# A change to a kernel

A Trainium2 kernel in raw Bass. Each change is traced through the code before it is run; then its result is given, and at the end why.

## The inputs

From the reference program:

~~~python
kernel_name = 'mk_lm_tower_d1_tok_ids512_r4_56e98f'
~~~

The reference program's inputs, by name, type and shape:

~~~text
x: int32 [128, 128]
L0_tok_conv_w: float32 [128, 8000, 3]
L0_attn_ln_g: float32 [128]
L0_attn_ln_b: float32 [128]
L0_attn_Wh: float32 [128, 512]
L0_attn_bh: float32 [512]
L0_attn_Wqk: float32 [128, 128]
L0_attn_bqk: float32 [128]
L0_attn_gamma: float32 [2, 128]
L0_attn_beta: float32 [2, 128]
L0_attn_Wo: float32 [256, 128]
L0_attn_bo: float32 [128]
L0_ffn_ln1_g: float32 [128]
L0_ffn_ln1_b: float32 [128]
L0_ffn_wq: float32 [128, 128]
L0_ffn_wk: float32 [128, 128]
L0_ffn_wv: float32 [128, 128]
L0_ffn_wo: float32 [128, 128]
L0_ffn_ln2_g: float32 [128]
L0_ffn_ln2_b: float32 [128]
L0_ffn_wr: float32 [128, 64]
L0_ffn_w1: float32 [64, 128, 512]
L0_ffn_b1: float32 [64, 512]
L0_ffn_w2: float32 [64, 512, 128]
L0_ffn_b2: float32 [64, 128]
~~~

## The kernel

This version passes the check below. Parts that the changes do not touch are left out, as marked.

~~~python
from contextlib import ExitStack
import numpy as np
import concourse.bass as bass
from concourse import mybir
F32 = mybir.dt.float32
BF16 = mybir.dt.bfloat16
I32 = mybir.dt.int32
U32 = mybir.dt.uint32
ALU = mybir.AluOpType
ACT = mybir.ActivationFunctionType
AX = mybir.AxisListType.X
P = 128
VOCAB = 8000
TAPS = 3
SEQS = 128
G = 4
GROUPS = SEQS // G
N = G * P
HEADS = 8
DH = P // HEADS
E = 64
FF = 512
FC = FF // P
TOKENS = SEQS * P
CAP = 2 * (TOKENS * 2 // E)
SLOTS = E * CAP
ROW = 132
EPS = 1e-5
BACK_PART = 2048
BACK_PARTS = TOKENS * 2 // BACK_PART
NOWHERE = 1 << 24
(C_LNG, C_LNB, C_BQK, C_GA0, C_GA1, C_BE0, C_BE1, C_BG0, C_BG1,
 C_L1G, C_L1B, C_L2G, C_L2B) = range(13)
NVEC = 13
def after(eng, sem, value):
    if not isinstance(value, int) or value > 0:
        eng.wait_ge(sem, value)
def pipelined(eng, body, lag, pairs_from=2):
    for i in range(2 * pairs_from):
        body(i, i // 2, i % 2, lambda l, i=i: 0 <= i - l)
    with eng.Fori(pairs_from, GROUPS // 2) as pair:
        for parity in range(2):
            body(pair * 2 + parity, pair, parity, lambda l: True)
    for i in range(GROUPS, GROUPS + lag):
        body(i, i // 2, i % 2, lambda l, i=i: i - l < GROUPS)
def settle(eng, s):
    eng.sem_inc(s.settled, 1)
class Shared:
    pass
def constants(nc, ctx, s, ins):
    def sb(name, shape, dt=F32):
        return ctx.enter_context(nc.sbuf_tensor(name, shape, dt))
# ... lines 53 to 56 left out
    s.counts = sb("counts", [1, E], I32)
    s.expo = sb("expo", [P, 2 * G])
    const_ready = s.const_ready = ctx.enter_context(nc.semaphore("const_ready"))
    s.settled = ctx.enter_context(nc.semaphore("settled"))
    vec_loaded = ctx.enter_context(nc.semaphore("vec_loaded"))
    with nc.Block() as block:
        @block.sync
        def _(sp):
            sp.dma_start(s.vec[:], ins["vecs"]).then_inc(vec_loaded, 16)
            sp.wait_ge(vec_loaded, 16)
        @block.gpsimd
        def _(pool):
            nc.gpsimd.memset(s.ident[:], 1.0).then_inc(const_ready, 1)
            nc.gpsimd.memset(s.expo[:], -0.5).then_inc(const_ready, 1)
            pool.wait_ge(const_ready, 2)
            nc.gpsimd.affine_select(out=s.ident[:], in_=s.ident[:], compare_op=ALU.is_equal, fill=0.0,
                                    base=0, pattern=[[-1, P]], channel_multiplier=1).then_inc(const_ready, 1)
            pool.wait_ge(const_ready, 3)
def phase1(nc, s, ins):
    with ExitStack() as ctx:
        def sb(name, shape, dt=F32):
            return ctx.enter_context(nc.sbuf_tensor("a_" + name, shape, dt))
        def sem(name):
            return ctx.enter_context(nc.semaphore("a_" + name))
# ... lines 81 to 109 left out
        bank = [ctx.enter_context(nc.psum_tensor(f"a_bank{i}", [P, 512], F32)) for i in range(8)]
# ... lines 111 to 121 left out
        LOADS = 6
        PAIR0 = 3
        with nc.Block() as block:
# ... lines 125 to 139 left out
            def _(pool):
# ... lines 141 to 147 left out
                def body(i, pair, par, on):
                    if on(0):
# ... lines 150 to 155 left out
                        for t in range(G):
                            nc.gpsimd.indirect_dma_start(
                                emb[par][:, t, :], None, ins["table"],
                                bass.IndirectOffsetOnAxis(ap=idx[par][:, t:t + 1], axis=0),
                                bounds_check=VOCAB - 1, oob_is_err=False).then_inc(emb_in[par], 16)
                    if on(1):
                        g, b = i - 1, 1 - par
                        pool.wait_ge(mv_done, G * g + G)
                        after(pool, n_done, g - 1)
                        settle(pool, s)
                        nc.gpsimd.tensor_scalar(ve[:, 0, :], mv[b][:, :, 1], EPS, None, ALU.add).then_inc(ve_done, 1)
                        nc.gpsimd.tensor_scalar(ve[:, 1, :], mv[b][:, :, 1], 1.0 + EPS, EPS * EPS,
                                                ALU.mult, ALU.add).then_inc(ve_done, 1)
                        pool.wait_ge(ve_done, 2 * g + 2)
                        settle(pool, s)
# ... lines 171 to 177 left out
                        nc.gpsimd.tensor_tensor(s.h[:, bass.ds(g * G, G), :], u[:], hb[:],
                                                ALU.add).then_inc(hu_done, 1)
                pipelined(pool, body, 1)
            @block.tensor
            def _(pe):
                pe.wait_ge(loaded, 16 * LOADS)
                pe.wait_ge(shift_made, 4)
                def body(i, pair, par, on):
# ... lines 186 to 204 left out
                    if on(2):
                        pe.wait_ge(nt_done, g + 1)
                        after(pe, vb_done, 2 * g)
                        nc.tensor.matmul(b_x[:], wqk[:], nt[b][:], start=True, stop=True).then_inc(z_ps, 1)
                        nc.tensor.matmul(b_y[:], wh[:, 2 * P:3 * P], nt[b][:], start=True, stop=True).then_inc(g_ps, 1)
                    if on(3):
                        pe.wait_ge(qk_done, 2 * w + 2)
# ... lines 212 to 216 left out
                    if on(2):
                        pe.wait_ge(z_done, g + 1)
                        nc.tensor.matmul(b_x[:], wh[:, 3 * P:4 * P], nt[b][:], start=True, stop=True).then_inc(g_ps, 1)
                    if on(4):
                        pe.wait_ge(vg_done, 2 * x + 2)
# ... lines 222 to 235 left out
                    if on(0):
# ... lines 237 to 239 left out
                        nc.tensor.matmul(b_conv[:], up[:], emb[par][:, :, 2 * P:3 * P], start=False,
                                         stop=True).then_inc(conv_done, 1)
                pipelined(pe, body, 4, PAIR0)
            @block.scalar
# ... lines 244 to 268 left out
            def _(dve):
# ... lines 270 to 273 left out
                def body(i, pair, par, on):
# ... lines 275 to 277 left out
                    if on(2):
                        dve.wait_ge(nt_ps, g + 1)
                        after(dve, v_ps, 2 * (g - 1))
                        nc.vector.tensor_scalar(nt[b][:], b_n[:], s.vec[:, C_LNG:C_LNG + 1], s.vec[:, C_LNB:C_LNB + 1],
                                                ALU.mult, ALU.add).then_inc(nt_done, 1)
                    if on(4):
                        after(dve, o_ps, x)
# ... lines 285 to 287 left out
                    if on(2):
                        dve.wait_ge(z_done, g + 1)
                        after(dve, sim_ps, g - 1)
                        for dst, ga, be in ((q, C_GA0, C_BE0), (k, C_GA1, C_BE1)):
                            nc.vector.tensor_scalar(dst[b][:], z[b][:], s.vec[:, ga:ga + 1], s.vec[:, be:be + 1],
                                                    ALU.mult, ALU.add).then_inc(qk_done, 1)
                    if on(3):
                        dve.wait_ge(sim_ps, w + 1)
                        after(dve, at_done, w)
                        nc.vector.tensor_scalar(r[:], b_s[:], 0.0, 1.0 / P, ALU.max, ALU.mult).then_inc(r_done, 1)
                    if on(1):
# ... lines 299 to 310 left out
                        nc.vector.tensor_tensor(hb[:], h0[d][:], bo[:].rearrange("p (t n) -> p t n", t=1).to_broadcast([P, G, P]),
                                                ALU.add).then_inc(hb_done, 1)
                    if on(4):
                        dve.wait_ge(o_ps, x + 1)
                        dve.wait_ge(hu_done, x + 1)
                        hs = s.h[:, bass.ds(x * G, G), :]
                        nc.vector.tensor_tensor(hs, b_o[:].rearrange("p (t n) -> p t n", t=G), hs,
                                                ALU.add).then_inc(h1_done, 1)
                    if on(2):
                        for half, bk in enumerate((b_y, b_x)):
                            dve.wait_ge(v_ps, 2 * g + 1 + half)
                            after(dve, v_done, 2 * (g - 1) + 1 + half)
                            nc.vector.tensor_tensor(
                                vpre[:, 2 * half:2 * half + 2, :], bk[:].rearrange("p (j n) -> p j n", j=2),
                                bv[:].rearrange("p (j n) -> p j n", j=1).to_broadcast([P, 2, 2 * P]),
                                ALU.add).then_inc(vb_done, 1)
                    if on(0):
                        dve.wait_ge(conv_done, i + 1)
                        after(dve, n_done, i - 1)
                        after(dve, hb_done, i - 1)
                        nc.vector.tensor_tensor(h0[par][:], b_conv[:].rearrange("p (t n) -> p t n", t=G),
                                                emb[par][:, :, P:2 * P], ALU.add).then_inc(h0_done, 1)
                        dve.wait_ge(h0_done, i + 1)
                        after(dve, mv_done, G * i)
# ... lines 335 to 342 left out
def quads(eng, body, lag, first=3):
    for i in range(4 * first):
        body(i, i // 4, i % 4, lambda l, i=i: 0 <= i - l)
    with eng.Fori(first, GROUPS // 4) as quad:
        for ph in range(4):
            body(quad * 4 + ph, quad, ph, lambda l: True)
    for i in range(GROUPS, GROUPS + lag):
        body(i, i // 4, i % 4, lambda l, i=i: i - l < GROUPS)
def phase2(nc, s, ins):
    with ExitStack() as ctx:
        def sb(name, shape, dt=F32):
            return ctx.enter_context(nc.sbuf_tensor("b_" + name, shape, dt))
        def several(name, shape, dt=F32, count=2):
            return [sb(f"{name}{i}", shape, dt) for i in range(count)]
        def sem(name):
            return ctx.enter_context(nc.semaphore("b_" + name))
        def bank(name, cols=512):
            return ctx.enter_context(nc.psum_tensor("b_" + name, [P, cols], F32))
# ... lines 361 to 364 left out
        lane32 = sb("lane32", [P, 1], I32)
        lane_f = sb("lane_f", [P, 1])
        side = sb("side", [P, 4])
        iota_e = sb("iota_e", [P, E], I32)
        iota_f = sb("iota_f", [P, E])
        payload = sb("payload", [P, SEQS, 2], I32)
        before_f = sb("before_f", [P, P])
        before = sb("before", [P, P], BF16)
        ones = sb("ones", [P, P], BF16)
        one_row = sb("one_row", [1, P])
        bn = sb("bn", [P, G, 6])
        mv = several("mv", [P, G, 2])
        ve = sb("ve", [P, 2, G])
        nm = sb("nm", [P, G])
        rs = several("rs", [P, 4, G])
        n = several("n", [P, G, P])
        nn = several("nn", [P, G, P], count=4)
        xt = sb("xt", [P, N])
        q = several("q", [P, N])
# ... lines 384 to 396 left out
        nm2 = sb("nm2", [P, G])
        rs2 = several("rs2", [P, 2, G])
        rows = several("rows", [P, G, 2, ROW], count=4)
        x2t = sb("x2t", [P, N])
        lg = sb("lg", [P, G, E])
        top = sb("top", [P, G, 8])
        topi = sb("topi", [P, G, 8], U32)
        ixf = sb("ixf", [P, G, 2])
        oh = sb("oh", [P, G * 2, E], BF16)
        base = sb("base", [1, E])
        pm = sb("pm", [P, G * 2, E])
        pos = sb("pos", [P, G * 2])
        slot = sb("slot", [P, G * 2])
        sidx = several("sidx", [P, G * 2], I32)
        gap = sb("gap", [P, SEQS])
        far = sb("far", [P, SEQS * 2])
        egap = sb("egap", [P, SEQS])
        kept = sb("kept", [P, SEQS, 2])
        gsum = sb("gsum", [P, SEQS])
        p_s = bank("s", 2048)
        p_v, p_m, b_x, b_y = bank("v"), bank("m"), bank("x"), bank("y")
        loaded, made, sided, filled = sem("loaded"), sem("made"), sem("sided"), sem("filled")
        bn_done, mv_done, ve_done, pow_done, rs_done = sem("bn"), sem("mv"), sem("ve"), sem("pow"), sem("rs")
        n_done, nn_done, nt_ps, xt_done = sem("n"), sem("nn"), sem("nt_ps"), sem("xt")
        q_ps, q_done, k_ps, k_done, v_ps, v_done = (sem(x) for x in ("q_ps", "q", "k_ps", "k", "v_ps", "v"))
        s_ps, mx_done, mt_ps, qa_done, st_ps, ex_done = (sem(x) for x in ("s_ps", "mx", "mt_ps", "qa", "st_ps", "ex"))
        pv_ps, u_done, ta_ps, rd_done, att_done = (sem(x) for x in ("pv_ps", "u", "ta_ps", "rd", "att"))
        at_ps, at_done, wo_ps, xa_done, sum_done = (sem(x) for x in ("at_ps", "at", "wo_ps", "xa", "sum"))
        bn2_done, mv2_done, ve2_done, pow2_done, rs2_done = (sem(x) for x in ("bn2", "mv2", "ve2", "pow2", "rs2"))
        n2_done, rows_done, x2_ps, x2_done, lg_ps, lg_done = (
            sem(x) for x in ("n2", "rows", "x2_ps", "x2", "lg_ps", "lg"))
        top_done, topi_done, ixf_done, gap_done, oh_done = (sem(x) for x in ("top", "topi", "ixf", "gap", "oh"))
        cum_ps, pm_done, pos_done, spot_done, slot_done = (sem(x) for x in ("cum_ps", "pm", "pos", "spot", "slot"))
        egap_done, gate_done, counted, zeros_made, zeroed = (
            sem(x) for x in ("egap", "gate", "counted", "zeros_made", "zeroed"))
        scattered = [sem(f"scattered{i}") for i in range(4)]
        LOADS = 5
        LAG = 8
        SCATTERS = 2 * G
        M_EVEN, M_ODD, ONE_EVEN, ONE_ODD = range(4)
        def pair_cols(r, half):
            return slice(r * 512 + half * 256, r * 512 + half * 256 + 256)
        with nc.Block() as block:
            @block.sync
            def _(sp):
                for dst, src in ((wq, "wq"), (wk, "wk"), (wv, "wv"), (wo, "wo"), (wr, "wr")):
                    sp.dma_start(dst[:], ins[src]).then_inc(loaded, 16)
                sp.wait_ge(loaded, 16 * LOADS)
                sp.wait_ge(zeros_made, 1)
                with sp.Fori(0, BACK_PARTS) as part:
                    sp.wait_ge(wo_ps, (part + 1) * (GROUPS // BACK_PARTS))
                    sp.dma_start(ins["back_parts"][bass.ds(part * P, P)], zeros[:]).then_inc(zeroed, 16)
                sp.wait_ge(zeroed, 16 * BACK_PARTS)
            @block.gpsimd
            def _(pool):
                made_n = [0]
                def make(ins_):
                    ins_.then_inc(made, 1)
                    made_n[0] += 1
                nc_g = nc.gpsimd
                make(nc_g.iota(lane[:], pattern=[[1, 1]], base=0, channel_multiplier=1))
                make(nc_g.memset(before_f[:], 1.0))
                make(nc_g.memset(ones[:], 1.0))
                make(nc_g.memset(one_row[:], 1.0))
                make(nc_g.iota(iota_e[:], pattern=[[1, E]], base=0, channel_multiplier=0))
                make(nc_g.iota(payload[:].rearrange("p s k -> p (s k)"), pattern=[[2 * P, SEQS], [1, 2]], base=0,
                               channel_multiplier=2))
                for b in range(4):
                    make(nc_g.memset(rows[b][:], 0.0))
                for b in range(2):
                    make(nc_g.memset(vone[b][:], 1.0))
                make(nc_g.memset(mxp[:], 0.0))
                make(nc_g.memset(base[:], 0.0))
# ... lines 470 to 477 left out
                def body(i, quad, ph, on):
# ... lines 479 to 481 left out
                    if on(8):
                        pool.wait_ge(slot_done, z + 1)
                        pool.wait_ge(rows_done, 2 * z + 2)
                        settle(pool, s)
                        for t in range(G):
                            for kk in range(2):
                                nc_g.indirect_dma_start(
                                    ins["slots"],
                                    bass.IndirectOffsetOnAxis(ap=sidx[d8 % 2][:, 2 * t + kk:2 * t + kk + 1], axis=0),
                                    rows[d8][:, t, kk, :], None, bounds_check=SLOTS - 1,
                                    oob_is_err=False).then_inc(scattered[d8], 16)
                    if on(6):
                        pool.wait_ge(n2_done, r + 1)
                        settle(pool, s)
                        nc_g.tensor_copy(rows[d6][:, :, 1, 0:P], rows[d6][:, :, 0, 0:P]).then_inc(rows_done, 1)
                        nc_g.tensor_copy(rows[d6][:, :, :, P:P + 1].bitcast(I32).rearrange("p t k a -> p t (k a)"),
                                         payload[:, bass.ds(r * G, G), :]).then_inc(rows_done, 1)
                    if on(0):
# ... lines 500 to 504 left out
                        settle(pool, s)
                        nc_g.tensor_scalar(ve[:, 0, :], mv[b][:, :, 1], EPS, None, ALU.add).then_inc(ve_done, 1)
                        nc_g.tensor_scalar(ve[:, 1, :], mv[b][:, :, 1], 1.0 + EPS, EPS * EPS,
                                           ALU.mult, ALU.add).then_inc(ve_done, 1)
                        nc_g.tensor_scalar(nm[:], mv[b][:, :, 0], -1.0, None, ALU.mult).then_inc(ve_done, 1)
                        pool.wait_ge(ve_done, 3 * i + 3)
                        settle(pool, s)
# ... lines 512 to 518 left out
                    if on(5):
                        pool.wait_ge(xa_done, f + 1)
                        settle(pool, s)
                        hs = s.h[:, bass.ds(f * G, G), :]
                        nc_g.tensor_tensor(hs, xa[c5][:], hs, ALU.add).then_inc(sum_done, 1)
                        pool.wait_ge(mv2_done, G * f + G)
                        after(pool, rs2_done, f)
                        after(pool, n2_done, f - 1)
                        settle(pool, s)
                        nc_g.tensor_scalar(ve2[:], mv2[c5][:, :, 1], EPS, None, ALU.add).then_inc(ve2_done, 1)
                        nc_g.tensor_scalar(nm2[:], mv2[c5][:, :, 0], -1.0, None, ALU.mult).then_inc(ve2_done, 1)
                        pool.wait_ge(ve2_done, 2 * f + 2)
                        settle(pool, s)
                        nc_g.tensor_tensor(rs2[c5][:, 0, :], ve2[:], s.expo[:, 0:G], ALU.pow).then_inc(pow2_done, 1)
                        pool.wait_ge(pow2_done, f + 1)
                        settle(pool, s)
                        nc_g.tensor_tensor(rs2[c5][:, 1, :], rs2[c5][:, 0, :], nm2[:], ALU.mult).then_inc(rs2_done, 1)
                quads(pool, body, LAG)
                for b in range(4):
                    pool.wait_ge(scattered[b], 16 * SCATTERS * (GROUPS // 4))
            @block.tensor
            def _(pe):
                pe.wait_ge(loaded, 16 * LOADS)
                pe.wait_ge(made, s.made2)
                def body(i, quad, ph, on):
# ... lines 544 to 549 left out
                    def scores(h):
                        pair = 2 * w + h
                        pe.wait_ge(q_done, w + 1)
                        pe.wait_ge(k_done, 2 * w + 2)
                        after(pe, ex_done, pair - 1)
                        for half in range(2):
                            t = 2 * h + half
                            for r4 in range(4):
                                lane4 = slice(32 * r4, 32 * r4 + 32)
                                last = nc.tensor.matmul(p_s[:, pair_cols(r4, half)], q[c][lane4, t * P:(t + 1) * P],
                                                        kp[c][lane4, :, t * P:(t + 1) * P], start=True, stop=True)
                        last.then_inc(s_ps, 1)
                    def turned_scores(grp, buf, h, newest):
                        pair = 2 * grp + h
                        pe.wait_ge(mx_done, newest)
                        pe.wait_ge(qa_done, pair + 1)
                        for half in range(2):
                            t = 2 * h + half
                            for eo in range(2):
                                for r4 in range(4):
                                    lane4 = slice(32 * r4, 32 * r4 + 32)
                                    at = r4 * 512 + (2 * half + eo) * P
                                    last = nc.tensor.matmul(p_s[:, at:at + P], kp[buf][lane4, eo, t * P:(t + 1) * P],
                                                            qa[h][lane4, 2 * half + eo, :], start=True, stop=True)
                        last.then_inc(st_ps, 1)
                    def turn_max(h):
                        pair = 2 * w + h
                        pe.wait_ge(mx_done, pair + 1)
                        after(pe, att_done, pair - 2)
                        for k4 in range(4):
                            at = k4 * P + 16 * (k4 % 2)
                            last = nc.tensor.transpose(p_m[:, k4 * P:(k4 + 1) * P], mxp[:, at:at + P], s.ident[:])
                        last.then_inc(mt_ps, 1)
                    def weigh(h):
                        pair = 2 * x + h
                        pe.wait_ge(ex_done, pair + 1)
                        pe.wait_ge(v_done, x + 1)
                        after(pe, u_done, pair)
                        for half in range(2):
                            for eo in range(2):
                                k4 = 2 * half + eo
                                for r4 in range(4):
                                    last = nc.tensor.matmul(p_v[32 * r4:32 * r4 + 32, k4 * P:(k4 + 1) * P],
                                                            vone[d][:, 2 * h + half, 2 * r4 + eo, :], et[h][:, r4, k4, :],
                                                            start=True, stop=True)
                        last.then_inc(pv_ps, 1)
                    def turn_out(h):
                        pair = 2 * x + h
                        pe.wait_ge(u_done, pair + 1)
                        if on(3):
                            pe.wait_ge(qa_done, pair + 3)
                        else:
                            after(pe, att_done, pair)
                        for k4 in range(4):
                            last = nc.tensor.transpose(p_m[:, k4 * P:(k4 + 1) * P], uu[h][:, k4 * P:(k4 + 1) * P], s.ident[:])
                        last.then_inc(ta_ps, 1)
# ... lines 606 to 612 left out
                        last.then_inc(nt_ps, 1)
                    if on(5):
                        pe.wait_ge(att_done, 2 * f + 2)
                        after(pe, lg_done, r)
                        for t in range(G):
                            last = nc.tensor.transpose(b_y[:, t * P:(t + 1) * P], att[e][:, t, :], s.ident[:])
                        last.then_inc(at_ps, 1)
                    if on(4):
                        if on(7):
                            pe.wait_ge(pm_done, 2 * o)
                        weigh(0)
                        turned_scores(x, d, 1, 2 * x + 3 if on(3) else 2 * x + 2)
                    if on(3):
                        turn_max(0)
                    if on(5):
                        pe.wait_ge(at_done, f + 1)
                        for t in range(G):
                            last = nc.tensor.matmul(b_y[:, t * P:(t + 1) * P], att_t[:, t * P:(t + 1) * P], wo[:],
                                                    start=True, stop=True)
                        last.then_inc(wo_ps, 1)
                    if on(2):
                        pe.wait_ge(xt_done, g + 1)
                        nc.tensor.matmul(b_x[:], wq[:], xt[:], start=True, stop=True).then_inc(q_ps, 1)
                    if on(4):
                        turn_out(0)
                    if on(3):
                        scores(1)
                    if on(7):
                        pe.wait_ge(oh_done, o + 1)
                        after(pe, pm_done, 2 * o)
                        if on(4):
                            pe.wait_ge(u_done, 2 * x + 1)
                        by_rank = oh[:].rearrange("p (t k) e -> p k t e", k=2)
                        for kk in range(2):
                            nc.tensor.matmul(p_v[:, 0:G * E], before[:], by_rank[:, kk], start=(kk == 0), stop=False,
                                             skip_group_check=True)
                        for t in range(G):
                            for kk in range(2):
                                nc.tensor.matmul(
                                    p_v[:, (t + 1) * E:(G + 1) * E].rearrange("p (t e) -> p t e", e=E), ones[:],
                                    by_rank[:, kk, t:t + 1, :].to_broadcast([P, G - t, E]), start=False, stop=False,
                                    skip_group_check=True)
                        nc.tensor.matmul(p_v[:, 0:(G + 1) * E].rearrange("p (t e) -> p t e", e=E), one_row[:],
                                         base[:].rearrange("p (a e) -> p a e", a=1).to_broadcast([1, G + 1, E]),
                                         start=False, stop=True, skip_group_check=True).then_inc(cum_ps, 1)
                    if on(2):
                        pe.wait_ge(q_done, g + 1)
                        nc.tensor.matmul(b_x[:], wk[:], xt[:], start=True, stop=True).then_inc(k_ps, 1)
                    if on(6):
                        pe.wait_ge(n2_done, r + 1)
                        if on(5):
                            pe.wait_ge(xa_done, f + 1)
                        after(pe, lg_done, r)
                        for t in range(G):
                            last = nc.tensor.transpose(b_y[:, t * P:(t + 1) * P], rows[d6][:, t, 0, 0:P], s.ident[:])
                        last.then_inc(x2_ps, 1)
                    if on(3):
                        turned_scores(w, c, 0, 2 * w + 2)
                    if on(4):
                        if on(7):
                            pe.wait_ge(pm_done, 2 * o + 2)
                        weigh(1)
                    if on(3):
                        turn_max(1)
                    if on(2):
                        pe.wait_ge(k_done, 2 * g + 2)
                        for t in range(G):
                            last = nc.tensor.matmul(b_x[:, t * P:(t + 1) * P], xt[:, t * P:(t + 1) * P], wv[:],
                                                    start=True, stop=True)
                        last.then_inc(v_ps, 1)
# ... lines 683 to 692 left out
            def _(act):
                act.wait_ge(made, s.made2)
                act.wait_ge(sided, 6)
                def body(i, quad, ph, on):
# ... lines 697 to 702 left out
                    def exps(grp, h):
                        pair = 2 * grp + h
                        act.wait_ge(st_ps, pair + 1)
                        after(act, pv_ps, pair - 1)
                        nc.scalar.activation(et[h][:].rearrange("p a k n -> p (a k n)"), p_s[:], ACT.Exp).then_inc(ex_done, 1)
                    def unload(h):
                        pair = 2 * x + h
                        act.wait_ge(pv_ps, pair + 1)
                        after(act, ta_ps, pair - 1)
                        nc.scalar.copy(uu[h][:], p_v[:]).then_inc(u_done, 1)
                    if on(2):
                        act.wait_ge(nt_ps, g + 1)
# ... lines 715 to 779 left out
                quads(act, body, LAG - 1)
                act.wait_ge(gap_done, GROUPS)
                nc.scalar.activation(egap[:], gap[:], ACT.Exp).then_inc(egap_done, 1)
            @block.vector
            def _(dve):
                V = nc.vector
# ... lines 786 to 795 left out
                def stats(src, bnb, mvb, bn_sem, mv_sem, k0):
                    after(dve, mv_sem, G * k0)
                    settle(dve, s)
                    for t in range(G):
                        V.bn_stats(bnb[:, t, :], src(t)).then_inc(bn_sem, 1)
                    for t in range(G):
                        dve.wait_ge(bn_sem, G * k0 + t + 1)
                        settle(dve, s)
                        V.bn_aggr(mvb[:, t, :], bnb[:, t, :]).then_inc(mv_sem, 1)
                def body(i, quad, ph, on):
# ... lines 806 to 809 left out
                    def maxes(h):
                        pair = 2 * w + h
                        dve.wait_ge(s_ps, pair + 1)
                        after(dve, mt_ps, pair)
                        V.tensor_reduce(mxp[:, 16:16 + 4 * P].rearrange("p (k r z) -> p r k z", k=4, z=32)[:, :, :, 0],
                                        p_s[:].rearrange("p (r k j) -> p r k j", r=4, k=4), AX, ALU.max,
                                        negate=True).then_inc(mx_done, 1)
                    def lower(h):
                        pair = 2 * w + h
                        dve.wait_ge(mt_ps, pair + 1)
                        after(dve, st_ps, pair - 1)
                        V.tensor_tensor(qa[h][:].rearrange("p (s e) n -> p s e n", e=2),
                                        p_m[:].rearrange("p (s e n) -> p s e n", s=2, e=2),
                                        q[c][:, 2 * h * P:2 * h * P + 2 * P].rearrange("p (s e n) -> p s e n", s=2, e=1)
                                        .to_broadcast([P, 2, 2, P]), ALU.add).then_inc(qa_done, 1)
                    def normalise(h):
                        pair = 2 * x + h
                        dve.wait_ge(ta_ps, pair + 1)
                        after(dve, at_ps, x - 1)
                        out4 = p_m[:].rearrange("p (k r z) -> p k r z", k=4, z=32)
                        V.reciprocal(rd[:], out4[:, :, :, DH]).then_inc(rd_done, 1)
                        dve.wait_ge(rd_done, pair + 1)
                        V.tensor_tensor(att[d][:, 2 * h:2 * h + 2, :].rearrange("p t (e r z) -> p (t e) r z", e=2, z=DH),
                                        out4[:, :, :, 0:DH],
                                        rd[:].rearrange("p k (r z) -> p k r z", z=1).to_broadcast([P, 4, 4, DH]),
                                        ALU.mult).then_inc(att_done, 1)
# ... lines 836 to 859 left out
                    if on(5):
# ... lines 861 to 864 left out
                        V.tensor_tensor(xa[e][:], b_y[:].rearrange("p (t n) -> p t n", t=G), nn[(ph - 5) % 4][:],
                                        ALU.add).then_inc(xa_done, 1)
                    if on(4):
                        normalise(0)
                    if on(0):
                        after(dve, rs_done, i - 1)
                        settle(dve, s)
                        stats(lambda t: s.h[:, bass.ds(i * G + t, 1), :].rearrange("p a n -> p (a n)"), bn, mv[ph % 2],
                              bn_done, mv_done, i)
                    if on(3):
                        maxes(1)
                    if on(7):
                        dve.wait_ge(cum_ps, o + 1)
                        V.tensor_tensor(
                            pm[:].rearrange("p (t k) e -> p t k e", k=2),
                            p_v[:, 0:G * E].rearrange("p (t a e) -> p t a e", a=1, e=E).to_broadcast([P, G, 2, E]),
                            oh[:].rearrange("p (t k) e -> p t k e", k=2), ALU.mult).then_inc(pm_done, 1)
                        V.tensor_copy(base[:], p_v[0:1, G * E:(G + 1) * E]).then_inc(pm_done, 1)
                        dve.wait_ge(pm_done, 2 * o + 1)
                        V.tensor_reduce(pos[:], pm[:], AX, ALU.add).then_inc(pos_done, 1)
                        dve.wait_ge(pos_done, o + 1)
                        V.scalar_tensor_tensor(slot[:], ixf[:].rearrange("p t k -> p (t k)"), float(CAP), pos[:],
                                               ALU.mult, ALU.add).then_inc(spot_done, 1)
                        V.tensor_scalar(far[:, bass.ds(o * 2 * G, 2 * G)], pos[:], float(CAP), float(NOWHERE),
                                        ALU.is_ge, ALU.mult).then_inc(spot_done, 1)
                        dve.wait_ge(spot_done, 2 * o + 2)
                        if on(9):
                            dve.wait_ge(scattered[(ph - 9) % 4], (quad + (ph - 9) // 4 + 1) * (16 * SCATTERS))
                        V.tensor_tensor(sidx[(ph - 7) % 2][:], slot[:], far[:, bass.ds(o * 2 * G, 2 * G)],
                                        ALU.add).then_inc(slot_done, 1)
                    if on(5):
                        dve.wait_ge(xa_done, f + 1)
                        after(dve, rs2_done, f - 1)
                        settle(dve, s)
                        stats(lambda t: xa[e][:, t, :], bn2, mv2[e], bn2_done, mv2_done, f)
                    if on(3):
                        lower(1)
                    if on(4):
                        normalise(1)
                quads(dve, body, LAG - 1)
                dve.wait_ge(pm_done, 2 * GROUPS)
                V.tensor_copy(s.counts[:], base[:]).then_inc(counted, 1)
                dve.wait_ge(slot_done, GROUPS)
                V.tensor_scalar(kept[:].rearrange("p s k -> p (s k)"), far[:], 0.0, None, ALU.is_equal).then_inc(gate_done, 1)
                dve.wait_ge(egap_done, 1)
                V.tensor_scalar(gsum[:], egap[:], 1.0, None, ALU.add).then_inc(gate_done, 1)
                dve.wait_ge(gate_done, 2)
                V.reciprocal(gsum[:], gsum[:]).then_inc(gate_done, 1)
                dve.wait_ge(gate_done, 3)
                V.tensor_tensor(s.gates[:, :, 0], gsum[:], kept[:, :, 0], ALU.mult).then_inc(gate_done, 1)
                V.tensor_tensor(egap[:], gsum[:], egap[:], ALU.mult).then_inc(gate_done, 1)
                dve.wait_ge(gate_done, 5)
                V.tensor_tensor(s.gates[:, :, 1], egap[:], kept[:, :, 1], ALU.mult).then_inc(gate_done, 1)
                dve.wait_ge(gate_done, 6)
                dve.wait_ge(counted, 1)
def phase3(nc, s, ins):
    UNIT = ((0, 1), (1, 1), (2, 2), (4, 4))
    NU = len(UNIT)
    BUFS = 4
    assert sum(n for _, n in UNIT) * P == CAP
    with ExitStack() as ctx:
        def sb(name, shape, dt=F32):
            return ctx.enter_context(nc.sbuf_tensor("c_" + name, shape, dt))
        def sem(name):
            return ctx.enter_context(nc.semaphore("c_" + name))
# ... lines 930 to 936 left out
        p_x, p_y = ([ctx.enter_context(nc.psum_tensor(f"c_{x}{i}", [P, 512], F32)) for i in range(2)] for x in ("px", "py"))
        p_h = [ctx.enter_context(nc.psum_tensor(f"c_ph{i}", [P, 512], F32)) for i in range(FC)]
# ... lines 939 to 947 left out
            def step(i, quad, ph, on):
                if on(0):
                    eng.load(regs[ph], s.counts[0:1, bass.ds(i, 1)])
                body(i, quad, ph, on, lambda l: regs[(ph - l) % 4])
# ... lines 952 to 971 left out
        def counting(eng, done, e, steps=1):
            def skipped(u):
                eng.wait_ge(done, (e * NU + u) * steps)
                eng.sem_inc(done, (NU - u) * steps)
            return skipped
        with nc.Block() as block:
# ... lines 978 to 983 left out
                    def load(u):
                        first, n = UNIT[u]
                        sp.dma_start(xin[ph][:, first:first + n, :],
                                     ins["slots"][bass.ds(e * CAP + first * P, n * P)].rearrange("(p t) n -> p t n", t=n)
                                     ).then_inc(x_loaded[ph][u], 16)
                    def skipped(u):
                        for v in range(u, NU):
                            sp.sem_inc(x_loaded[ph][v], 16)
# ... lines 992 to 998 left out
            def _(pe):
                def body(i, quad, ph, on, count):
                    def turn(u):
                        e, b = i, ph
                        first, n = UNIT[u]
                        pe.wait_ge(x_loaded[b][u], 16 * quad + 16)
                        after(pe, xt_done, NU * e + u - 1)
                        for t in range(n):
                            last = nc.tensor.transpose(p_x[u % 2][:, t * P:(t + 1) * P], xin[b][:, first + t, 0:P], s.ident[:])
                        last.then_inc(x_ps, 1)
                    def layer1(u):
# ... lines 1010 to 1016 left out
                        for ch in range(FC):
                            if u > 0:
                                pe.wait_ge(ht_done, FC * (NU * e + u - 1) + ch + 1)
                            nc.tensor.matmul(p_h[ch][:, 0:n * P], w12[b][:, 0:FF].rearrange("p (f c) -> p c f", c=FC)[:, ch, :],
                                             xt[b % 2][:, cols], start=True, stop=True).then_inc(h_ps, 1)
                    def layer2(u):
                        e, b = i - 2, (ph - 2) % 4
                        first, n = UNIT[u]
                        pe.wait_ge(ht_done, FC * (NU * e + u) + FC)
                        after(pe, y_done, NU * e + u - 1)
                        for t in range(n):
                            for ch in range(FC):
                                last = nc.tensor.matmul(p_y[u % 2][:, t * P:(t + 1) * P],
                                                        ht[b % 2][:, ch, (first + t) * P:(first + t + 1) * P],
                                                        w12[b][:, FF + ch * P:FF + (ch + 1) * P], start=(ch == 0), stop=(ch == FC - 1))
                        last.then_inc(y_ps, 1)
# ... lines 1033 to 1049 left out
                    def gelu(u):
                        e, b = i - 1, (ph - 1) % 2
                        first, n = UNIT[u]
                        if u == 0:
                            after(act, y_ps, NU * (e - 2) + NU)
                        for ch in range(FC):
                            act.wait_ge(h_ps, FC * (NU * e + u) + ch + 1)
                            settle(act, s)
                            nc.scalar.activation(ht[b][:, ch, first * P:(first + n) * P], p_h[ch][:, 0:n * P],
                                                 ACT.Gelu_apprx_tanh, bias=b1[:, bass.ds(e * FC + ch, 1)]).then_inc(ht_done, 1)
# ... lines 1060 to 1064 left out
            def _(dve):
                def body(i, quad, ph, on, count):
                    def affine(u):
                        e, b = i, ph % 2
                        first, n = UNIT[u]
                        if u == 0:
                            after(dve, h_ps, FC * (NU * (e - 2) + NU))
                        dve.wait_ge(x_ps, NU * e + u + 1)
                        nc.vector.tensor_scalar(xt[b][:, first * P:(first + n) * P], p_x[u % 2][:, 0:n * P],
                                                s.vec[:, C_L2G:C_L2G + 1], s.vec[:, C_L2B:C_L2B + 1],
                                                ALU.mult, ALU.add).then_inc(xt_done, 1)
                    def result(u):
                        e, b = i - 2, (ph - 2) % 4
                        first, n = UNIT[u]
                        dve.wait_ge(y_ps, NU * e + u + 1)
                        if u == 0:
                            after(dve, buffers_sent, e - 1)
                        nc.vector.tensor_tensor(y[b % 2][:, first:first + n, :],
                                                p_y[u % 2][:, 0:n * P].rearrange("p (t n) -> p t n", t=n),
                                                w12[b][:, 2 * FF:].rearrange("p (t n) -> p t n", t=1).to_broadcast([P, n, P]),
                                                ALU.add).then_inc(y_done, 1)
                    if on(0):
                        affine(0)
# ... lines 1088 to 1095 left out
            def _(pool):
# ... lines 1097 to 1099 left out
                def body(i, quad, ph, on, count):
                    def keep_dest(u):
                        e, b = i, ph
                        first, n = UNIT[u]
                        pool.wait_ge(x_loaded[b][u], 16 * quad + 16)
                        settle(pool, s)
                        nc.gpsimd.tensor_copy(dest[b][:, first:first + n],
                                              xin[b][:, first:first + n, P:P + 1].bitcast(I32).rearrange("p t a -> p (t a)")
                                              ).then_inc(dest_done, 1)
                    def send(u):
                        e, b = i - 2, (ph - 2) % 4
                        first, n = UNIT[u]
                        pool.wait_ge(y_done, NU * e + u + 1)
                        pool.wait_ge(dest_done, NU * e + u + 1)
                        settle(pool, s)
                        for t in range(first, first + n):
                            nc.gpsimd.indirect_dma_start(
                                ins["back"], bass.IndirectOffsetOnAxis(ap=dest[b][:, t:t + 1], axis=0),
                                y[b % 2][:, t, :], None, bounds_check=2 * TOKENS - 1, oob_is_err=False).then_inc(sent[u], 16)
                        pool.reg_add(issued[u], issued[u], 16 * n)
                    def landed(u):
                        pool.wait_ge(sent[u], issued[u])
                        settle(pool, s)
# ... lines 1123 to 1133 left out
def phase4(nc, s, ins, out):
    BUFS = 4
    with ExitStack() as ctx:
        def sb(name, shape, dt=F32):
            return ctx.enter_context(nc.sbuf_tensor("d_" + name, shape, dt))
        def sem(name):
            return ctx.enter_context(nc.semaphore("d_" + name))
# ... lines 1141 to 1147 left out
        def groups(eng, body):
            for i in range(BUFS):
                body(i, 0, i)
            with eng.Fori(1, GROUPS // BUFS) as quad:
                for ph in range(BUFS):
                    body(quad * BUFS + ph, quad, ph)
        with nc.Block() as block:
            @block.sync
            def _(sp):
                def body(i, quad, ph):
                    after(sp, res_done, i - BUFS + 1)
                    sp.dma_start(got[ph][:], ins["back_tokens"][:, bass.ds(i * G, G)]).then_inc(got_in[ph], 16)
                groups(sp, body)
            @block.scalar
            def _(act):
                def body(i, quad, ph):
                    act.wait_ge(got_in[ph], 16 * quad + 16)
                    after(act, res_done, i - 1)
                    for t in range(G):
                        last = nc.scalar.activation(second[ph % 2][:, t, :], got[ph][:, t, 1, :], ACT.Copy,
                                                    scale=s.gates[:, bass.ds(i * G + t, 1), 1])
                    last.then_inc(second_done, 1)
                groups(act, body)
            @block.vector
            def _(dve):
                def body(i, quad, ph):
                    dve.wait_ge(got_in[ph], 16 * quad + 16)
                    for t in range(G):
                        last = nc.vector.scalar_tensor_tensor(
                            part[ph % 2][:, t, :], got[ph][:, t, 0, :], s.gates[:, bass.ds(i * G + t, 1), 0],
                            s.h[:, bass.ds(i * G + t, 1), :].rearrange("p a n -> p (a n)"), ALU.mult, ALU.add)
                    last.then_inc(part_done, 1)
                    dve.wait_ge(part_done, i + 1)
                    dve.wait_ge(second_done, i + 1)
                    after(dve, stored[ph], 16 * quad)
                    nc.vector.tensor_tensor(res[ph][:], part[ph % 2][:], second[ph % 2][:], ALU.add).then_inc(res_done, 1)
                groups(dve, body)
            @block.gpsimd
            def _(pool):
                def body(i, quad, ph):
                    pool.wait_ge(res_done, i + 1)
                    settle(pool, s)
                    pool.dma_start(out[:, bass.ds(i * G, G)], res[ph][:]).then_inc(stored[ph], 16)
                groups(pool, body)
                for b in range(BUFS):
                    pool.wait_ge(stored[b], 16 * (GROUPS // BUFS))
_DRAM = ["table", "ids", "vecs", "Wh", "bh", "bo", "Wqk", "Wo", "wq", "wk", "wv", "wo", "wr", "w12", "b1"]
def build(nc, ins, out):
    slots = nc.dram_tensor("slots", [SLOTS, ROW], F32).ap()
    back = nc.dram_tensor("back", [2 * TOKENS, P], F32).ap()
# ... lines 1198 to 1209 left out
def kernel(**inputs):
# ... lines 1211 to 1230 left out
    ins = {k: nc.dram_tensor("in_" + k, arrays[k].shape, mybir.dt.from_np(arrays[k].dtype), kind="ExternalInput").ap()
           for k in _DRAM}
    out = nc.dram_tensor("out", [SEQS, P, P], F32, kind="ExternalOutput").ap()
# ... lines 1234 to 1237 left out
~~~

## The check

Each version is built for the chip and then run in the instruction-level simulator with its race detector on. The run must end, and the outputs must be finite and agree with the reference within bounds. A version can fail by a data race, a semaphore race, a deadlock, NaN or inf, wrong values, a read of memory that it has not written, or a refusal by the build. The simulator fills memory that was never written with NaN and refuses most reads of bytes that still belong to an earlier tile.

## Change 1, to the kernel above

~~~diff
--- before.py
+++ after.py
@@ -371,7 +371,6 @@
         before_f = sb("before_f", [P, P])
         before = sb("before", [P, P], BF16)
         ones = sb("ones", [P, P], BF16)
-        one_row = sb("one_row", [1, P])
         bn = sb("bn", [P, G, 6])
         mv = several("mv", [P, G, 2])
         ve = sb("ve", [P, 2, G])
@@ -403,7 +402,8 @@
         topi = sb("topi", [P, G, 8], U32)
         ixf = sb("ixf", [P, G, 2])
         oh = sb("oh", [P, G * 2, E], BF16)
-        base = sb("base", [1, E])
+        base = sb("base", [P, E])
+        cb = sb("cb", [P, G, E])
         pm = sb("pm", [P, G * 2, E])
         pos = sb("pos", [P, G * 2])
         slot = sb("slot", [P, G * 2])
@@ -426,7 +426,8 @@
         n2_done, rows_done, x2_ps, x2_done, lg_ps, lg_done = (
             sem(x) for x in ("n2", "rows", "x2_ps", "x2", "lg_ps", "lg"))
         top_done, topi_done, ixf_done, gap_done, oh_done = (sem(x) for x in ("top", "topi", "ixf", "gap", "oh"))
-        cum_ps, pm_done, pos_done, spot_done, slot_done = (sem(x) for x in ("cum_ps", "pm", "pos", "spot", "slot"))
+        cum_ps, cb_done, pm_done, pos_done, spot_done, slot_done = (
+            sem(x) for x in ("cum_ps", "cb", "pm", "pos", "spot", "slot"))
         egap_done, gate_done, counted, zeros_made, zeroed = (
             sem(x) for x in ("egap", "gate", "counted", "zeros_made", "zeroed"))
         scattered = [sem(f"scattered{i}") for i in range(4)]
@@ -457,7 +458,6 @@
                 make(nc_g.iota(lane[:], pattern=[[1, 1]], base=0, channel_multiplier=1))
                 make(nc_g.memset(before_f[:], 1.0))
                 make(nc_g.memset(ones[:], 1.0))
-                make(nc_g.memset(one_row[:], 1.0))
                 make(nc_g.iota(iota_e[:], pattern=[[1, E]], base=0, channel_multiplier=0))
                 make(nc_g.iota(payload[:].rearrange("p s k -> p (s k)"), pattern=[[2 * P, SEQS], [1, 2]], base=0,
                                channel_multiplier=2))
@@ -639,7 +639,7 @@
                         scores(1)
                     if on(7):
                         pe.wait_ge(oh_done, o + 1)
-                        after(pe, pm_done, 2 * o)
+                        after(pe, cb_done, 2 * o)
                         if on(4):
                             pe.wait_ge(u_done, 2 * x + 1)
                         by_rank = oh[:].rearrange("p (t k) e -> p k t e", k=2)
@@ -648,13 +648,11 @@
                                              skip_group_check=True)
                         for t in range(G):
                             for kk in range(2):
-                                nc.tensor.matmul(
+                                last = nc.tensor.matmul(
                                     p_v[:, (t + 1) * E:(G + 1) * E].rearrange("p (t e) -> p t e", e=E), ones[:],
-                                    by_rank[:, kk, t:t + 1, :].to_broadcast([P, G - t, E]), start=False, stop=False,
-                                    skip_group_check=True)
-                        nc.tensor.matmul(p_v[:, 0:(G + 1) * E].rearrange("p (t e) -> p t e", e=E), one_row[:],
-                                         base[:].rearrange("p (a e) -> p a e", a=1).to_broadcast([1, G + 1, E]),
-                                         start=False, stop=True, skip_group_check=True).then_inc(cum_ps, 1)
+                                    by_rank[:, kk, t:t + 1, :].to_broadcast([P, G - t, E]), start=False,
+                                    stop=(t == G - 1 and kk == 1), skip_group_check=True)
+                        last.then_inc(cum_ps, 1)
                     if on(2):
                         pe.wait_ge(q_done, g + 1)
                         nc.tensor.matmul(b_x[:], wk[:], xt[:], start=True, stop=True).then_inc(k_ps, 1)
@@ -670,7 +668,7 @@
                         turned_scores(w, c, 0, 2 * w + 2)
                     if on(4):
                         if on(7):
-                            pe.wait_ge(pm_done, 2 * o + 2)
+                            pe.wait_ge(cb_done, 2 * o + 2)
                         weigh(1)
                     if on(3):
                         turn_max(1)
@@ -875,12 +873,16 @@
                         maxes(1)
                     if on(7):
                         dve.wait_ge(cum_ps, o + 1)
+                        V.tensor_tensor(cb[:], p_v[:, 0:G * E].rearrange("p (t e) -> p t e", e=E),
+                                        base[:].rearrange("p (a e) -> p a e", a=1).to_broadcast([P, G, E]),
+                                        ALU.add).then_inc(cb_done, 1)
+                        dve.wait_ge(cb_done, 2 * o + 1)
+                        V.tensor_tensor(base[:], p_v[:, G * E:(G + 1) * E], base[:], ALU.add).then_inc(cb_done, 1)
                         V.tensor_tensor(
                             pm[:].rearrange("p (t k) e -> p t k e", k=2),
-                            p_v[:, 0:G * E].rearrange("p (t a e) -> p t a e", a=1, e=E).to_broadcast([P, G, 2, E]),
+                            cb[:].rearrange("p t (a e) -> p t a e", a=1).to_broadcast([P, G, 2, E]),
                             oh[:].rearrange("p (t k) e -> p t k e", k=2), ALU.mult).then_inc(pm_done, 1)
-                        V.tensor_copy(base[:], p_v[0:1, G * E:(G + 1) * E]).then_inc(pm_done, 1)
-                        dve.wait_ge(pm_done, 2 * o + 1)
+                        dve.wait_ge(pm_done, o + 1)
                         V.tensor_reduce(pos[:], pm[:], AX, ALU.add).then_inc(pos_done, 1)
                         dve.wait_ge(pos_done, o + 1)
                         V.scalar_tensor_tensor(slot[:], ixf[:].rearrange("p t k -> p (t k)"), float(CAP), pos[:],
@@ -902,8 +904,8 @@
                     if on(4):
                         normalise(1)
                 quads(dve, body, LAG - 1)
-                dve.wait_ge(pm_done, 2 * GROUPS)
-                V.tensor_copy(s.counts[:], base[:]).then_inc(counted, 1)
+                dve.wait_ge(cb_done, 2 * GROUPS)
+                V.tensor_copy(s.counts[:], base[0:1, :]).then_inc(counted, 1)
                 dve.wait_ge(slot_done, GROUPS)
                 V.tensor_scalar(kept[:].rearrange("p s k -> p (s k)"), far[:], 0.0, None, ALU.is_equal).then_inc(gate_done, 1)
                 dve.wait_ge(egap_done, 1)
~~~

### Trace

1. The diff, hunk by hunk.
- `one_row` [1, P] loses its allocation and, further on, its memset under `make`.
- `base` grows from [1, E] to [P, E]; `cb` [P, G, E] F32 is new.
- Semaphore `cb_done` is added beside `pm_done`.
- On the tensor queue at `on(7)`, `after(pe, pm_done, 2 * o)` becomes `after(pe, cb_done, 2 * o)`.
- The `one_row` by `base` matmul goes; the `cum_ps` increment moves to the last `ones` matmul, which takes `stop`.
- Before `weigh(1)` the wait becomes `cb_done, 2 * o + 2`.
- On the vector queue, `cb` and `base` are computed by two adds that increment `cb_done`; `pm` reads `cb`; the `base` copy that incremented `pm_done` goes; the local wait becomes `pm_done, o + 1`.
- The tail waits `cb_done, 2 * GROUPS` and copies `base[0:1, :]`.

2. Allocation. `cb` costs 4 x 64 x 4 = 1024 bytes a partition. `one_row` gives back 128 x 4 = 512, and `base` keeps 256 because a one-partition tensor already reserves those bytes everywhere. Net growth is 512 bytes; the full total cannot be formed because allocations are left out.

3. Is `base` initialised on all partitions? `make(nc_g.memset(base[:], 0.0))` follows the new shape and covers 128 partitions. The tensor queue begins with `pe.wait_ge(made, s.made2)`, and the vector engine's first read of `base` follows `dve.wait_ge(cum_ps, 1)`. The line setting `s.made2` is left out; if it comes from `made_n[0]`, dropping one `make` drops the count with it. No printed line contradicts that.

4. Are the sums the same? `p_v[:, 0:256]` receives `before` times both ranks, with `start=True` on the first matmul. That clears the bank's has_written bits, so columns 256 to 319 are first written by the `ones` matmul of t = 0, whose range is 64 to 319. That is the overwrite-where-clear behaviour the Trainium skill's PSUM page states. `ones` is [P, P], so every partition of columns 256 to 319 holds the group's totals; adding `base` on each partition keeps the running count there. `cb` is prefix plus old `base`, as the deleted matmul supplied. `base[0:1, :]` yields the counts. The arithmetic closes.

5. Are the new vector operands legal? Each add takes one input from PSUM and one from SBUF, both F32, within the single PSUM input that the PSUM page allows. `cb[:].rearrange("p t (a e) -> p t a e", a=1)` broadcasts to [P, 4, 2, 64], matching `pm` and `oh`. Nothing refuses.

6. Is the new vector sequence ordered? The `cb` add increments `cb_done` to 2o + 1 and the next line waits on that, so `base` is overwritten after its read and `pm` reads a finished `cb`. The `base` add brings the count to 2o + 2. For group o + 1 the tensor queue waits `cb_done >= 2(o + 1)` before its matmuls, and `cum_ps` o + 2 follows them, so the next `cb` add sees the new `base`. `pm` is finished before the next `cb` write because `dve.wait_ge(pm_done, o + 1)` stands between. This part closes on those waits.

7. Which increments does `pm_done` now receive? Before, the `pm` multiply and the `base` copy each gave one, hence 2 per group and the old local wait of 2o + 1. Now only the multiply carries `.then_inc(pm_done, 1)`. After groups 0 to o - 1 the value is o, not 2o.

8. Which waits on `pm_done` remain? The wait at `on(7)` and the one before `weigh(1)` were moved to `cb_done`; the vector tail was too. One printed line is in no hunk. In the tensor body, under `if on(4):`, before `weigh(0)`:
`if on(7):` / `pe.wait_ge(pm_done, 2 * o)`.
It still asks for two increments per group. Other uses may stand in left-out body lines; they are not needed here.

9. Running the trips. The definition of `o` is left out, but `on(7)` with `oh_done, o + 1` places it at i - 7.
- i = 7, o = 0: the line waits for 0 and passes. Later in that body the cumulative matmuls run and give `cum_ps` = 1. The vector body 7 multiplies and gives `pm_done` = 1, `cb_done` = 2.
- i = 8, o = 1: `on(4)` and `on(7)` are both true, since the prologue covers i = 0 to 11 and `on` is `0 <= i - l`. The tensor queue reaches `pe.wait_ge(pm_done, 2)` with `pm_done` at 1.

10. Can anything raise it to 2? The next `pm_done` increment is the multiply of vector body 8, behind `dve.wait_ge(cum_ps, 2)`. The second `cum_ps` increment belongs to the `ones` matmul under `on(7)` in tensor body 8, which stands below the blocked wait on the same queue. An instruction behind a blocked wait there is not issued. The tensor engine therefore waits on the vector engine for group 1 while the vector engine waits on the tensor engine for group 1. Could a left-out line give an extra `pm_done`? The passing version's exact local wait of 2o + 1 on its own multiply, and its tail wait of `2 * GROUPS`, fit two printed increments per group and no third. The cycle stands.

11. The remaining places. The wait `cb_done, 2 * o + 2` before `weigh(1)` would be met by the two adds of the same group, and both reads of `p_v` finish before `weigh(1)` overwrites the bank. At i = 7 this works. In the tail `cb_done` would total 64 for 32 groups, matching its wait. No race was found in the printed lines before i = 8.

12. Weighing. The arithmetic, operands and new ordering hold. The unmoved `pe.wait_ge(pm_done, 2 * o)` cannot be met at i = 8 on any schedule, because its increment depends on matmuls behind it. The forecast is that the run stops in phase 2 at the second routed group, with the tensor and vector queues each waiting on the other.

Verdict before the run: it deadlocks (chance of passing: 2 in 100).

### Result

The version deadlocked.

~~~text
DeadlockException: Deadlock detected!
simulate(): machine quiescent with 5 timeline(s) still parked — deadlock:
  Core 0: PE waits for DVE, DVE waits for PE.
  The program has branches, so an instruction said to be still to come may never run.
  Core 0: PE is stuck at I-3380 (EventSemaphore, just before kernel.py:592): b_pm (Sem190) is 1 and must be >= 2. DVE I-7013 (TensorTensor, kernel.py:881) would add 1, but comes 30 instructions after I-6968, where DVE is stuck; 14 more instructions would add to it.
  Core 0: DVE is stuck at I-6968 (EventSemaphore, just before kernel.py:819): b_mt_ps (Sem158) is 10 and must be >= 11. PE I-3421 (Matmult, kernel.py:581) would add 1, but comes 39 instructions after I-3380, where PE is stuck; 21 more instructions would add to it.
  Core 0: ACT is stuck at I-5770 (EventSemaphore, just before kernel.py:710): b_pv_ps (Sem162) is 8 and must be >= 9. PE I-3397 (Matmult, kernel.py:592) would add 1, but comes 17 instructions after I-3380, where PE is stuck; 23 more instructions would add to it.
  Core 0: SP is stuck at I-13556 (FusedRegOps, just before kernel.py:449): b_wo_ps (Sem169) is 3 and must be >= 4. PE I-3426 (Matmult, kernel.py:630) would add 1, but comes 43 instructions after I-3380, where PE is stuck; 12 more instructions would add to it.
  Core 0: PL is stuck at I-1738 (EventSemaphore, just before kernel.py:496): b_n2 (Sem177) is 2 and must be >= 3. ACT I-5776 (Activation, kernel.py:727) would add 1, but comes 5 instructions after I-5770, where ACT is stuck; 13 more instructions would add to it.
~~~

## Trying a fix

Step 8 names the line: `pe.wait_ge(pm_done, 2 * o)` before `weigh(0)`, the PE wait with `b_pm` at 1, needing 2. DVE I-7013 is step 10's blocked multiply. The repair must protect the `p_v` reads that moved to the two adds: wait for `cb_done`.

~~~diff
--- before.py
+++ after.py
@@ -620,5 +620,5 @@
                     if on(4):
                         if on(7):
-                            pe.wait_ge(pm_done, 2 * o)
+                            pe.wait_ge(cb_done, 2 * o)
                         weigh(0)
                         turned_scores(x, d, 1, 2 * x + 3 if on(3) else 2 * x + 2)
~~~

Groups 0 to o - 1 give `cb_done` exactly 2 * o, without matmuls behind this wait, so trip 8 can proceed. The count covers both adds that read `p_v`, so `weigh(0)` cannot overwrite them early; `pm` now reads `cb`. No allocation or increment is added. The remaining risk is a left-out vector line that still counts two `pm_done` per group, or an allocation total that cannot be formed. A pass is likely. Chance of passing: 85 in 100.

The patched version passed the check.

The pass confirms that this wait was the only one that stopped the run, and that no left-out line, the risk the forecast named, blocks it. The allocation total that the forecast also named was no longer a risk: the version that deadlocked had already been built, and the patch allocates nothing. The patched version was not run on a chip. The patch cures the fault: the wait now counts the two adds that read `p_v`. The wait before `weigh(1)` one trip earlier, on the same queue, already asks for that count, so the patched wait adds no order of its own. It gives up no part of the change, and the wait before `weigh(0)` no longer counts the `pm` multiply. The printed lines show no other place to mend.

## Why change 1 failed

The deciding rule, that a wait blocks its queue for good when its count can be completed only by work that depends on instructions behind it, comes from the code. The Trainium skill's page on hangs lists unsatisfiable semaphore waits as a cause, so a chip would hang too (not run). Before the change, the copy into `base` supplied the second increment, and the two counted instructions were the reads of `p_v` that `weigh(0)` must not overtake.

The trace in hindsight. Steps 7 to 9 decided it. One detail in step 10 is false: "the vector engine waits on the tensor engine for group 1". DVE parked earlier, at `dve.wait_ge(mt_ps, pair + 1)` in `lower`, with b_mt_ps at 10 of 11 (pair 10, so w = 5, h = 0); `dve.wait_ge(cum_ps, 2)` was not reached. The `mt_ps` increment it needed, PE I-3421, also comes behind the blocked PE wait, so the two engines still wait on each other. Step 9's definition of `o` and step 10's absence of a third increment rested on left-out lines; the message's 1 against 2 agrees with both. The pass of the patched version bears out the simulator side of steps 3 to 6 and 11; on a chip this is not run.

To carry over. When a change alters how many increments a semaphore receives per iteration, search every queue for waits on that semaphore, including those in no hunk, and recount each threshold over the trips and at the tail. Too few increments block a wait, and too many let it pass early.
